# A change to a kernel

A Trainium2 kernel in raw Bass. Each change is traced through the code before it is run; then its result is given, and at the end why.

## The inputs

From the reference program:

~~~python
kernel_name = 'mk_flamingo_gated_d4_seqx_r8_634b9e'
~~~

The reference program's inputs, by name, type and shape:

~~~text
x: float32 [8, 128, 512]
ctx_4096: float32 [8, 128, 512]
pos_BxS2: int32 [8, 128]
mask_BxSxS2_ik0: int32 [8, 128, 128]
g_xattn: float32 [4]
g_ffn: float32 [4]
L0_xattn_Wq: float32 [1536, 512]
L0_xattn_Wk: float32 [384, 512]
L0_xattn_Wv: float32 [384, 512]
L0_xattn_Wo: float32 [512, 1536]
L0_ffn_W_base: float32 [512, 512]
L0_ffn_gate_W: float32 [8, 512]
L0_ffn_A: float32 [8, 8, 512]
L0_ffn_B: float32 [8, 512, 8]
L1_ffn_W_base: float32 [512, 512]
L1_ffn_b_base: float32 [512]
L1_ffn_enc0: float32 [32, 512]
L1_ffn_enc1: float32 [8, 512]
L1_ffn_coefs0: float32 [3, 512, 32]
L1_ffn_coefs1: float32 [3, 512, 8]
L1_ffn_mask0: bool [3, 512, 32]
L1_ffn_mask1: bool [3, 512, 8]
L2_xattn_Wq: float32 [512, 4096]
L2_xattn_Wk: float32 [512, 1024]
L2_xattn_Wv: float32 [512, 1024]
L2_xattn_Wo: float32 [4096, 512]
L2_ffn_W_base: float32 [512, 512]
L2_ffn_b_base: float32 [512]
L2_ffn_W_router: float32 [8, 512]
L2_ffn_lora_A: float32 [8, 16, 512]
L2_ffn_lora_B: float32 [8, 512, 16]
L3_xattn_Wq: float32 [4096, 512]
L3_xattn_Wk: float32 [1024, 512]
L3_xattn_Wv: float32 [1024, 512]
L3_xattn_Wd: float32 [512, 4096]
L3_ffn_W_base: float32 [512, 512]
L3_ffn_b_base: float32 [512]
L3_ffn_W_gate: float32 [8, 512]
L3_ffn_W_thr: float32 [512]
L3_ffn_b_thr: float32 [1]
L3_ffn_A_w: float32 [8, 16, 512]
L3_ffn_B_w: float32 [8, 512, 16]
~~~

## The kernel

This version passes the check below. Parts that the changes do not touch are left out, as marked.

~~~python
from contextlib import ExitStack
import numpy as np
import concourse.bass as bass
from concourse import mybir
from concourse.alu_op_type import AluOpType as ALU
F32 = mybir.dt.float32
F32R = mybir.dt.float32r
I32 = mybir.dt.int32
U8 = mybir.dt.uint8
ACT = mybir.ActivationFunctionType
X_AXIS = mybir.AxisListType.X
B, P, D = 8, 128, 512
T = B * P
C = D // P
HALF = 4
GH = 4
# ... lines 17 to 33 left out
NORM_BANK = {"A0": 6, "F0": 0, "F1": 2, "A2": 2, "F2": 0, "A3": 2, "F3": 0}
NORM_BANKS = {"F1": 1}
# ... lines 36 to 84 left out
    def last_use(self, i, t):
        kind = {0: ("Q", 0), 1: ("K", 1), 2: ("Q", 1), 3: ("W", 1), 4: ("Q", 2)}[t]
        return max(n for n, task in enumerate(self.order) if task[3:5] == kind and task[5] <= i) + 1
    def kinds(self, want, b, pro):
        n = lambda k: sum(1 for kind, _ in self.fill[k] if kind in want)
        if pro:
            return sum(n(k) for k in range(3, b))
        return sum(n(k) for k in range(3, 8)) + sum(n(k) for k in range(b))
    def kinds_group(self, want):
        return sum(1 for f in self.fill.values() for kind, _ in f if kind in want)
    def index(self, want, g, b, k, when=NOW):
        if self.packed:
            return sum(1 for t in self.order[:self.place(g, b, k, when)] if t[3] in want)
        inside = sum(1 for kind, _ in self.fill[b][:k] if kind in want)
        base = self.kinds(want, b, when != NOW) + inside
        return base if when == PROLOGUE else self.kinds_group(want) * g + base
    def tile(self, g, b, k, when=NOW):
        if self.packed:
            n = self.place(g, b, k, when)
            return n, n % 2
        base = self.off[b] + k if when == NOW else self.prologue.index((b, k))
        return (base if when == PROLOGUE else self.per_group * g + base), base % 2
    def bank_user(self, i, b, k, when):
        if not self.packed:
            user = self.two_before(b, k, when)
            if user is None:
                return None
            pb, pk, pw = user
            kind = self.fill[pb][pk][0]
            return kind, self.index("KQ" if kind in "KQ" else kind, i, pb, pk, pw)
        n = self.place(i, b, k, when) - 2
        if n < 0:
            return None
        kind, ahead = self.order[n][3], self.order[:n]
        if kind == "W":
            return kind, sum(1 for t in ahead if t[3] == "W" or t[3] == "K" and t[5] % 2)
        return kind, sum(1 for t in ahead if t[3] in ("KQ" if kind in "KQ" else kind))
    def two_before(self, b, k, when):
        seq = self.prologue if when == PROLOGUE else [(s, j) for s in range(8) for j in range(len(self.fill[s]))]
        n = seq.index((b, k)) - 2
        if n >= 0:
            return seq[n] + (when,)
        if when == PROLOGUE:
            return None
        return self.prologue[n] + (BEFORE,)
    def ready(self, want, g, half):
        if self.packed:
            return sum(1 for t in self.order if t[3] in want and
                       (t[5] < g or t[5] == g and (half == 1 or self.half[t[1]] == 0)))
        if half == 1:
            return g * self.kinds_group(want) + self.kinds(want, 3, False)
        return g * self.kinds_group(want) + self.kinds(want, 7, True)
def build(nc, inp, out):
    ctx = ExitStack()
    with ctx:
        sem = lambda name: ctx.enter_context(nc.semaphore(name))
        cursor = [384]
        def region(size):
            at = cursor[0]
            cursor[0] += (size + 31) // 32 * 32
            return at
        def at(name, shape, dt, offset):
            return nc.alloc_sbuf_tensor_at(name, shape, dt, offset=offset)
        def new(name, shape, dt):
            size = int(np.prod(shape[1:])) * (1 if dt == U8 else 4)
            return at(name, shape, dt, region(size))
        x = new("x", [P, B, D], F32)
# ... lines 152 to 159 stand in the diff
        probs = new("probs", [P, GH * 2 * P], F32)
        ot_hi = new("ot_hi", [P, GH * P], F32R)
        ot_lo = new("ot_lo", [P, GH * P], F32R)
        vt = new("vt", [P, HALF * P], F32)
        xn = new("xn", [P, 2, D], F32)
        bias = new("bias", [P, D], F32)
        consts = new("consts", [P, 2 * P + NE + C], F32)
        ident, blk = consts[:, 0:P], consts[:, P:2 * P]
        iota8, pidx = consts[:, 2 * P:2 * P + NE], consts[:, 2 * P + NE:]
        kc = new("kc", [P, B, 16], F32)
        gates = new("gates", [P, 8], F32)
        tg = new("tg", [P, 8], F32)
        stats = new("stats", [P, SLOTS, 6], F32)
        mv = new("mv", [P, SLOTS, 2], F32)
        ve = new("ve", [P, SLOTS], F32)
        rstd = new("rstd", [P, SLOTS], F32)
        minus_half = new("minus_half", [P, 1], F32)
        negmax = new("negmax", [P, 2, GH], F32)
        nbias = new("nbias", [P, 2, GH], F32)
        st = new("st", [P, GH * P], F32)
        sums = new("sums", [P, 2, GH], F32)
        rsums = new("rsums", [P, 2, GH], F32)
        gt = new("gt", [P, 16, QUAD, NE], F32)
        gl = new("gl", [P, B, NE + 2], F32)
        thr = new("thr", [P, 8], F32)
        bthr = new("bthr", [P, 1], F32)
        assert cursor[0] <= nc.sbuf_usable_end
        Lq = [Layer("L0", 4, 96, 2, False, 0), Layer("L2", 8, 128, 1, True, 4), Layer("L3", 8, 128, 1, True, 6)]
        for L in Lq:
            n, hd, s = L.name, L.hd, L.sources
            kv = B * s * P * 4
            vb = B * s * hd * 4
            at_q, at_o = (r_wo, r_wq) if n == "L2" else (r_wq, r_wo)
            L.wq_hi = at(f"wq_hi{n}", [P, L.chunks, C, P], F32R, at_q)
            L.wq_lo = at(f"wq_lo{n}", [P, L.chunks, C, P], F32R, at_q + 8192)
            L.wkv_hi = at(f"wkv_hi{n}", [P, 2, C, P], F32R, r_wkv)
            L.wkv_lo = at(f"wkv_lo{n}", [P, 2, C, P], F32R, r_wkv + 4096)
            L.wo_hi = at(f"wo_hi{n}", [P, L.chunks, D], F32R, at_o)
            L.wo_lo = at(f"wo_lo{n}", [P, L.chunks, D], F32R, at_o + 8192)
            L.q_hi = at(f"q_hi{n}", [P, GH, T], F32R, r_q)
            L.q_lo = at(f"q_lo{n}", [P, GH, T], F32R, r_q + 16384)
            L.k_hi = at(f"k_hi{n}", [P, B, s, P], F32R, r_k)
            L.k_lo = at(f"k_lo{n}", [P, B, s, P], F32R, r_k + kv)
            L.v_hi = at(f"v_hi{n}", [P, B, s, hd], F32R, r_v)
            L.v_lo = at(f"v_lo{n}", [P, B, s, hd], F32R, r_v + vb)
            L.pt_hi = at(f"pt_hi{n}", [P, s, GH * P], F32R, r_pt)
            L.pt_lo = at(f"pt_lo{n}", [P, s, GH * P], F32R, r_pt + s * 2048)
        vw = {(0, 0): at("vw00", [P, HALF * P], F32, r_wq + 6144), (1, 0): at("vw10", [P, HALF * P], F32, r_wq + 14336),
              (0, 1): xn[:, 1], (1, 1): at("vw11", [P, HALF * P], F32, r_wo + 6144)}
        rope_a = at("rope_a", [P, 2, D], F32, r_pt + 4096)
        rope_b = at("rope_b", [P, D], F32, r_pt + 8192)
        cos2 = at("cos2", [P, T], F32, r_k + 8192)
        sin2 = at("sin2", [P, T], F32, r_k + 12288)
        rot3 = at("rot3", [P, 2, P], F32, r_k + 8192)
        mask2 = at("mask2", [P, B, P], F32, r_v + 8192)
        mask3 = at("mask3", [P, 1, P], F32, r_k + 8192 + 1024)
        mask_in = at("mask_in", [P, B, P], I32, r_v)
        FF = []
        for f, er, extra in ((0, 64, 0), (1, 0, 0), (2, 128, 0), (3, 128, 2)):
            n = er + NE + extra
            at_w = r_wo if f == 2 else r_wq
            at_a = r_wkv if f == 0 else r_k + 9728
            at_hi, at_lo, at_h = (r_q, r_q + 2048, r_q + 4096) if f == 0 else (r_q + 6144, r_q + 10240, r_q + 14336)
            FF.append(dict(
                f=f, er=er, cols=n,
                wt_hi=at(f"wt_hi{f}", [P, C, D], F32R, at_w),
                wt_lo=at(f"wt_lo{f}", [P, C, D], F32R, at_w + 8192),
                ag_hi=at(f"ag_hi{f}", [P, C, n], F32R, at_a) if er else None,
                ag_lo=at(f"ag_lo{f}", [P, C, n], F32R, at_a + 2208) if er else None,
                lb_hi=at(f"lb_hi{f}", [P, D], F32R, at_hi) if er else None,
                lb_lo=at(f"lb_lo{f}", [P, D], F32R, at_lo) if er else None,
                hw=at(f"hw{f}", [P, QUAD, P], F32, at_h) if er else None))
        ct_raw = at("ct_raw", [P, C, T], F32, r_q + 16384)
# ... lines 233 to 239 stand in the diff
        kvs_hi = at("kvs_hi", [P, B, P], F32R, r_q + 26624)
        kvs_lo = at("kvs_lo", [P, B, P], F32R, r_wo + 12288)
        sel = at("sel", [P, B, B * 8], F32R, r_q + 14336)
        spread = at("spread", [B * 8, B, P], F32R, r_q + 6144)
        tab_raw = at("tab_raw", [P, C, 2, P], F32, r_wo)
        tab_hi = at("tab_hi", [P, C, 2, P], F32R, r_wo + 4096)
        tab_lo = at("tab_lo", [P, C, 2, P], F32R, r_wo + 8192)
        pos_i = at("pos_i", [P, T], I32, r_k + 8192)
        pos_f = at("pos_f", [P, T], F32, r_k)
        pos_n = at("pos_n", [P, T], F32, r_k + 4096)
        onehot = [at(f"onehot{c}", [P, T], F32R, place)
                  for c, place in enumerate((r_v + 4096, r_v + 8192, r_k + 8192, r_k + 12288))]
        four = at("four", [P, C, D], F32, r_q + 16384)
        cf_in = at("cf_in", [P, C, 3, 40], F32, r_q + 24576)
        cm_in = at("cm_in", [P, C, 3, 40], I32, r_q + 26496)
        cm_f = at("cm_f", [P, C, 3, 40], F32, r_q + 28416)
        ws = at("ws", [P, C, 40], F32, r_q + 30336)
        enc = at("enc", [40, D], F32, r_q + 10240)
        gk = at("gk", [40, D], F32, r_q + 12288)
        bcs = at("bcs", [P, 2, D], F32, r_q + 16384)
        rec = at("rec", [B * 8, 2, D // 2], F32, r_q + 20480)
        rec_hi = at("rec_hi", [B * 8, 2, D // 2], F32R, r_q + 22528)
        rec_lo = at("rec_lo", [B * 8, 2, D // 2], F32R, r_q + 24576)
        strip = lambda ap, b: ap[:, :, b * P:(b + 1) * P]
        ps = ctx.enter_context(nc.psum_tensor("ps", [P, 8, 512], F32))
        S_BANK, T_BANK, ST_BANK, O_BANK, Y_BANK = 2, 4, 5, 6, 7
        for L in Lq:
            L.s_proj = sem(f"{L.name}_proj")
            L.s_rope = sem(f"{L.name}_rope") if L.rope else None
            L.s_rsum = sem(f"{L.name}_rsum") if L.rope else None
            L.s_qk_head = sem(f"{L.name}_qk_head")
            L.s_qk = sem(f"{L.name}_qk")
            L.s_w = sem(f"{L.name}_w")
            L.s_v_head = sem(f"{L.name}_v_head")
            L.s_v = sem(f"{L.name}_v")
            L.s_s = sem(f"{L.name}_s")
            L.s_kq = sem(f"{L.name}_kq") if L.rope else None
            L.s_st = sem(f"{L.name}_st") if L.rope else None
            L.s_smax = sem(f"{L.name}_smax")
            L.s_nb = None if L.rope else sem(f"{L.name}_nb")
            L.s_e = sem(f"{L.name}_e")
            L.s_rs = sem(f"{L.name}_rs")
            L.s_p = sem(f"{L.name}_p")
            L.s_t = sem(f"{L.name}_t")
            L.s_pt_head = sem(f"{L.name}_pt_head")
            L.s_pt = sem(f"{L.name}_pt")
            L.s_o = sem(f"{L.name}_o")
            L.s_o_head = sem(f"{L.name}_o_head")
            L.s_ot = sem(f"{L.name}_ot")
            L.s_y = sem(f"{L.name}_y")
            L.s_x = sem(f"{L.name}_x")
        raw_in = [sem(f"raw_in{i}") for i in range(RAW)]
        w_head = sem("w_head")
        w_done = sem("w_done")
        x_in = [sem(f"x_in{j}") for j in range(B // 2)]
        ct_in = [sem(f"ct_in{h}") for h in range(2)]
        ct_head, ct_done, ct_rest = sem("ct_head"), sem("ct_done"), sem("ct_rest")
        cst_in, cst, sel_dma, sel_done = sem("cst_in"), sem("cst"), sem("sel_dma"), sem("sel_done")
        g_in, g_tanh = sem("g_in"), sem("g_tanh")
        ln_var, ln_rstd, ln_xn = sem("ln_var"), sem("ln_rstd"), sem("ln_xn")
        ln_sh = sem("ln_sh")
        ln_t, ln_head, ln_done = sem("ln_t"), sem("ln_head"), sem("ln_done")
        chain = sem("chain")
        pchain = sem("pchain")
        f_h, f_ev, f_t, f_y = sem("f_h"), sem("f_ev"), sem("f_t"), sem("f_y")
        f_nmax, f_exp, f_hw = sem("f_nmax"), sem("f_exp"), sem("f_hw")
        f_thead, f_tdone, f_x = sem("f_thead"), sem("f_tdone"), sem("f_x")
# ... lines 307 to 345 left out
        def triple(pe, dst, l_hi, l_lo, r_hi, r_lo, start, stop):
            pe.matmul(dst, l_hi, r_hi, start=start, stop=False)
            pe.matmul(dst, l_hi, r_lo, start=False, stop=False)
            return pe.matmul(dst, l_lo, r_hi, start=False, stop=stop)
        block = ctx.enter_context(nc.Block())
        @block.sync
        def _(sp):
# ... lines 353 to 415 left out
            def context(c, h):
                half = slice(h * HALF * P, (h + 1) * HALF * P)
# ... lines 418 to 459 left out
            sp.dma_start(pos_i[:], inp["pos"].broadcast_to([P, T])).then_inc(pos_in, 16)
# ... lines 461 to 485 left out
        def _(pe):
            def norm_transpose(phase, b):
# ... lines 488 to 497 left out
                for c in range(C):
                    mm = pe.transpose(ps[:, NORM_BANK[phase] + b % NORM_BANKS.get(phase, 2), c * P:(c + 1) * P],
                                      xn[:, b % 2, c * P:(c + 1) * P], ident)
                mm.then_inc(ln_t, 1)
            def attention(L, phase):
                base, hd, after = W_BASE[phase], L.hd, "F" + phase[1]
                def fillers(b, i, when=NOW, only=None):
                    half = L.half[b]
                    tok = slice(half * HALF * P, (half + 1) * HALF * P)
                    ahead = 0 if when == PROLOGUE or b < 3 else 1
                    for k, (kind, n) in enumerate(L.tasks(i, b, when)):
# ... lines 509 to 522 left out
                        if kind == "V":
                            pe.wait_ge(L.s_w, L.index("V", i, b, k, when) + 1)
                            rows = vw[n, half] if L.packed and L.owner(i, b, when) % 2 else vt
                            for j in range(HALF):
                                mm = pe.transpose(ps[:, bank, j * hd:(j + 1) * hd], rows[0:hd, j * P:(j + 1) * P],
                                                  ident[0:hd, 0:hd])
                            mm.then_inc(L.s_proj, 1)
# ... lines 530 to 544 left out
                        src_hi, src_lo = (xt_hi, xt_lo) if kind == "Q" or n == 1 else (ct_hi, ct_lo)
                        w_hi, w_lo = {"Q": (L.wq_hi[:, n], L.wq_lo[:, n]), "K": (L.wkv_hi[:, 0], L.wkv_lo[:, 0]),
                                      "W": (L.wkv_hi[:, 1], L.wkv_lo[:, 1])}[kind]
                        for c in range(C):
                            mm = triple(pe, ps[:, bank, :], w_hi[:, c, :], w_lo[:, c, :],
                                        src_hi[:, c, tok], src_lo[:, c, tok], c == 0, c == C - 1)
                        mm.then_inc(L.s_proj, 1)
                def keys_queries(b, i, ahead=0):
# ... lines 553 to 556 left out
                    tok = slice(b * P, (b + 1) * P)
                    out = ps[:, ST_BANK, :].rearrange("p (h t) -> p h t", h=GH)
                    triple(pe, out, L.k_hi[:, b, 0], L.k_lo[:, b, 0], L.q_hi[:, :, tok], L.q_lo[:, :, tok],
                           True, True).then_inc(L.s_kq, 1)
                def scores(b, i):
                    bank = S_BANK + (b % 2 if L.sources == 1 else 0)
                    pe.wait_ge(L.s_e, B * i + b + 1)
                    if L.rope:
                        pe.wait_ge(L.s_st, B * i + b + 1)
                        for h in range(GH):
                            mm = pe.transpose(ps[:, bank, h * P:(h + 1) * P], st[:, h * P:(h + 1) * P], ident)
                        mm.then_inc(L.s_s, 1)
# ... lines 569 to 571 left out
                    for h in range(GH):
                        at_ = ps[:, bank + h * L.keys // 512, (h * L.keys) % 512:(h * L.keys) % 512 + L.keys]
                        mm = triple(pe, at_, L.q_hi[0:hd, h, b * P:(b + 1) * P], L.q_lo[0:hd, h, b * P:(b + 1) * P],
                                    L.k_hi[0:hd, b].rearrange("p s k -> p (s k)"),
                                    L.k_lo[0:hd, b].rearrange("p s k -> p (s k)"), True, True)
                    mm.then_inc(L.s_s, 1)
                def transposes(b, i):
# ... lines 579 to 581 left out
                    for h in range(GH):
                        for s in range(L.sources):
                            at_ = (h * L.sources + s) * P + (b % 2 * GH * P if L.rope else 0)
                            mm = pe.transpose(ps[:, T_BANK + s, h * P:(h + 1) * P], probs[:, at_:at_ + P], ident)
                    mm.then_inc(L.s_t, 1)
                def heads_out(b, i):
# ... lines 588 to 592 left out
                    for s in range(L.sources):
                        mm = triple(pe, ps[0:hd, O_BANK, :], L.v_hi[:, b, s], L.v_lo[:, b, s],
                                    L.pt_hi[:, s], L.pt_lo[:, s], s == 0, s == L.sources - 1)
                    mm.then_inc(L.s_o, 1)
                def out_proj(b, i):
# ... lines 598 to 603 left out
                    for h in range(L.chunks):
                        mm = triple(pe, ps[:, Y_BANK, :], ot_hi[:, h * P:(h + 1) * P],
                                    ot_lo[:, h * P:(h + 1) * P], L.wo_hi[:, h], L.wo_lo[:, h],
                                    h == 0, h == L.chunks - 1)
                    mm.then_inc(L.s_y, 1)
# ... lines 609 to 810 left out
                def groups():
                    if L.packed:
                        three_groups()
                    else:
                        with pe.Fori(0, L.groups - 1) as i:
                            group(i)
                steps = Steps()
                steps.scores, steps.transposes, steps.heads_out, steps.out_proj = scores, transposes, heads_out, out_proj
                steps.keys_queries, steps.fillers, steps.begin, steps.groups = keys_queries, fillers, begin, groups
                return steps
            def gates(f, b):
                rows, phase, F = slice(b * P, (b + 1) * P), f"F{f}", FF[f]
                pe.wait_ge(ln_done, LNT[phase] + b + 1)
                if b == 0:
                    pe.wait_ge(w_done, W_BASE[phase] + 1)
                if b >= 2:
                    pe.wait_ge(f_ev, FM[f] + b - 1)
                for c in range(C):
                    mm = triple(pe, ps[:, 2 + b % 2, 0:F["cols"]], xt_hi[:, c, rows], xt_lo[:, c, rows],
                                F["ag_hi"][:, c], F["ag_lo"][:, c], c == 0, c == C - 1)
                mm.then_inc(f_h, 1)
            def products(f, b):
                F, base, phase = FF[f], W_BASE[f"F{f}"], f"F{f}"
                rows = slice(b * P, (b + 1) * P)
                pe.wait_ge(ln_done, LNT[phase] + b + 1)
                if b == 0:
                    pe.wait_ge(w_done, base + (C + 1 if F["er"] else C))
                if b >= 4:
                    pe.wait_ge(f_x, FN[f] + b - 3)
                elif f == 0:
                    pe.wait_ge(Lq[0].s_x, B * Lq[0].groups + 1)
                elif f == 1:
                    pe.wait_ge(rot_out, b + 1)
                else:
                    L = Lq[f - 1]
                    pe.wait_ge((L.s_pt, L.s_st, L.s_ot, L.s_x)[b], B * L.groups + (1 if b == 3 else 0))
                for c in range(C):
                    mm = triple(pe, ps[:, 4 + b % 4, :], xt_hi[:, c, rows], xt_lo[:, c, rows],
                                F["wt_hi"][:, c], F["wt_lo"][:, c], c == 0, c == C - 1 and not F["er"])
                if not F["er"]:
                    mm.then_inc(f_y, 1)
            def turn(f, q):
                pe.wait_ge(f_hw, FQ[f] + q + 1)
                pe.wait_ge(ln_done, LNT[f"F{f}"] + 7 + q)
                for j in range(QUAD):
                    mm = pe.transpose(ps[0:FF[f]["er"], q, j * P:(j + 1) * P], FF[f]["hw"][:, j, 0:FF[f]["er"]], ident)
                mm.then_inc(f_t, 1)
            def experts(f, b):
                F, j = FF[f], slice(b % QUAD * P, (b % QUAD + 1) * P)
                er = F["er"]
                if b % QUAD == 0:
                    pe.wait_ge(f_tdone, FQ[f] + b // QUAD + 1)
                if b == 0:
                    pe.wait_ge(w_done, W_BASE[f"F{f}"] + C + 2)
                triple(pe, ps[:, 4 + b % 4, :], ot_hi[0:er, j], ot_lo[0:er, j], F["lb_hi"][0:er],
                       F["lb_lo"][0:er], False, True).then_inc(f_y, 1)
            def key_turn(b):
                pe.wait_ge(k_exp, b + 1)
                if b >= 2:
                    pe.wait_ge(k_done, b - 1)
                for c in range(C):
                    mm = pe.transpose(ps[:, 2 + b % 2, c * P:(c + 1) * P],
                                      probs[:, b % 2 * D + c * P:b % 2 * D + (c + 1) * P], ident)
                mm.then_inc(k_t, 1)
            def key_products(b):
                pe.wait_ge(k_done, b + 1)
# ... lines 877 to 886 stand in the diff
                pe.wait_ge(sel_done, 1)
                if h == 0:
                    pe.wait_ge(f_ev, FM[0] + 7)
                else:
                    pe.wait_ge(we_done, C)
                for k in range(B):
                    b, part = HALF * h + k // 2, slice(k % 2 * 2, k % 2 * 2 + 2)
                    pe.wait_ge(a_done, b + 1)
                    pe.matmul(ps[0:B * 8, bank, 0:D // 2], sel[:, k], strip(xt_hi, b)[:, part], start=k == 0, stop=False)
                    mm = pe.matmul(ps[0:B * 8, bank, 0:D // 2], sel[:, k], strip(xt_lo, b)[:, part], start=False,
                                   stop=k == B - 1)
                mm.then_inc(a_den, 1)
            def spread_out(b):
                h = b // HALF
                pe.wait_ge(sel_done, 2)
                pe.wait_ge(a_rdone, h + 1)
                if b == 0:
                    pe.wait_ge(we_done, 3)
                else:
                    pe.wait_ge(a_copy, b)
                for part in range(2):
                    k, cols = b % HALF * 2 + part, slice(part * D // 2, (part + 1) * D // 2)
                    pe.matmul(ps[:, 1, cols], spread[:, k], rec_hi[:, h], start=True, stop=False)
                    mm = pe.matmul(ps[:, 1, cols], spread[:, k], rec_lo[:, h], start=False, stop=True)
                mm.then_inc(a_bc, 1)
            def numerators(b):
                pe.wait_ge(k_kvdone, 1)
                pe.wait_ge(a_done, b + 1)
                if b == 0:
                    pe.wait_ge(f_ev, FM[0] + B)
                else:
                    pe.wait_ge(a_x, b)
                triple(pe, ps[:, 3, :], kvs_hi[:, b], kvs_lo[:, b], strip(xt_hi, b), strip(xt_lo, b),
                       True, True).then_inc(a_num, 1)
            def rope_table(k):
                t, tok = k // 2, slice(k % 2 * 512, (k % 2 + 1) * 512)
                pe.wait_ge(tab_done, 1)
                pe.wait_ge(oh, C)
                pe.wait_ge(f_x, 5 + k)
                for c in range(C):
                    pe.matmul(ps[:, 4 + k, :], tab_hi[:, c, t], onehot[c][:, tok], start=c == 0, stop=False)
                    mm = pe.matmul(ps[:, 4 + k, :], tab_lo[:, c, t], onehot[c][:, tok], start=False, stop=c == C - 1)
                mm.then_inc(oh_mm, 1)
            def l1_coefficients():
                pe.wait_ge(four_in, 64)
                pe.wait_ge(ws_done, 1)
                pe.wait_ge(f_tdone, 1)
                for c in range(C):
                    mm = pe.matmul(ps[0:40, 0, :], ws[:, c], four[:, c], start=c == 0, stop=c == C - 1)
                mm.then_inc(gk_mm, 1)
            def l1_weight(c):
                pe.wait_ge(gk_done, 1)
                if c == 0:
                    pe.wait_ge(f_tdone, 2)
                elif c >= 2:
                    pe.wait_ge(we_done, c - 1)
                pe.matmul(ps[:, 1 - c % 2, :], enc[:, c * P:(c + 1) * P], gk[:], start=True, stop=True).then_inc(we_mm, 1)
            def middle(a2, a3):
                last = Lq[1].groups - 1
                a2.scores(0, last)
                a2.keys_queries(1, last)
                a2.fillers(0, last, only=0)
                a2.keys_queries(2, last)
                a2.scores(1, last)
                a2.transposes(0, last)
                a2.fillers(0, last, only=1)
# ... lines 953 to 1320 left out
        def _(v):
            links = [0]
            def link(ins):
                links[0] += 1
                ins.then_inc(chain, 1)
                v.wait_ge(chain, links[0])
            def norm_stats(phase, b):
                n = LN[phase] + b
                at_ = b % SLOTS
                link(v.bn_stats(stats[:, at_], x[:, b]))
                link(v.bn_aggr(mv[:, at_], stats[:, at_]))
# ... lines 1332 to 1335 left out
            def norm_rows(phase, b):
# ... lines 1337 to 1341 left out
                v.tensor_scalar(xn[:, b % 2], x[:, b], mv[:, at_, 0:1], rstd[:, at_:at_ + 1],
                                ALU.subtract, ALU.mult).then_inc(ln_xn, 1)
            def norm_shift(phase, b):
                at_ = b % SLOTS
                v.wait_ge(ln_rstd, LN[phase] + b + 1)
                v.tensor_scalar(ve[:, at_:at_ + 1], mv[:, at_, 0:1], rstd[:, at_:at_ + 1], -1.0,
                                ALU.mult, ALU.mult).then_inc(ln_sh, 1)
            def norm_tail(phase, b):
                n = LNT[phase] + b
                v.wait_ge(ln_head, n + 1)
                cols = slice(b * P, (b + 1) * P)
# ... lines 1353 to 1358 left out
            def context_tail(p):
                half, chunks = slice(p // 2 * HALF * P, (p // 2 + 1) * HALF * P), slice(p % 2 * 2, p % 2 * 2 + 2)
                v.wait_ge(ct_head, p + 1)
                v.tensor_tensor(ct_lo[:, chunks, half], ct_raw[:, chunks, half], ct_hi[:, chunks, half],
                                ALU.subtract).then_inc(ct_done, 1)
            def scale_bias(f):
                v.wait_ge(b_in, 16 * (FB[f] + 1))
                v.tensor_scalar(bias[:], bias[:], tg[:, 2 * f + 1:2 * f + 2], None, ALU.mult).then_inc(b_tg, 1)
            def attention(L, phase):
                hd, after = L.hd, "F" + phase[1]
                def evacuate(b, k, i, when=NOW):
                    kind, n = L.tasks(i, b, when)[k]
                    half = L.half[b]
                    batches = slice(half * HALF, (half + 1) * HALF)
# ... lines 1373 to 1382 left out
                    if not L.rope:
# ... lines 1384 to 1389 left out
                        tok = slice(half * HALF * P, (half + 1) * HALF * P)
                        v.tensor_tensor(L.q_lo[0:hd, n, tok], ps[0:hd, bank, :], L.q_hi[0:hd, n, tok], ALU.subtract)
                        part = slice((P - hd) * n, (P - hd) * (n + 1))
                        v.tensor_tensor(L.q_lo[part, GH - 1, tok], ps[hd:P, bank, :], L.q_hi[part, GH - 1, tok],
# ... lines 1394 to 1403 left out
                    if L.name == "L2":
                        tok = slice(half * 512, (half + 1) * 512)
                        cos, sin = view(cos2[:, tok]), view(sin2[:, tok])
                    else:
                        cos, sin = (rot3[:, j:j + 1, :].to_broadcast([P, HALF, P]) for j in range(2))
                    v.tensor_tensor(view(rope_a[:, a]), view(ps[:, bank, :]), cos, ALU.mult)
                    v.tensor_tensor(view(rope_b[0:hp]), view(ps[hp:P, bank, :]), sin[0:hp], ALU.mult)
                    v.tensor_tensor(view(rope_b[hp:P]), view(ps[0:hp, bank, :]), sin[hp:P],
                                    ALU.mult).then_inc(L.s_rope, 1)
                def row_max(b, i):
# ... lines 1414 to 1416 left out
                    v.tensor_reduce(negmax[:, b % 2], sc, X_AXIS, ALU.max, negate=True).then_inc(L.s_smax, 1)
# ... lines 1418 to 1420 left out
                    v.tensor_scalar(nbias[:, b % 2], negmax[:, b % 2], L.scale, None, ALU.mult).then_inc(L.s_nb, 1)
                def masked(b, i, ahead=0):
# ... lines 1423 to 1426 left out
                    v.tensor_tensor(st[:].rearrange("p (h t) -> p h t", h=GH),
                                    ps[:, ST_BANK, :].rearrange("p (h t) -> p h t", h=GH),
                                    m.to_broadcast([P, GH, P]), ALU.add).then_inc(L.s_st, 1)
                def row_sum(b, i):
                    v.wait_ge(L.s_e, B * i + b + 1 + (2 // L.sources))
                    v.reciprocal(rsums[:, b % 2], sums[:, b % 2]).then_inc(L.s_rs, 1)
# ... lines 1433 to 1436 left out
                def ot_tail(b, i):
                    v.wait_ge(L.s_o_head, B * i + b + 1)
                    whole = L.chunks * P
                    ins = v.tensor_tensor(ot_lo[0:hd, 0:whole], ps[0:hd, O_BANK, 0:whole], ot_hi[0:hd, 0:whole],
                                          ALU.subtract)
                    if L.packed:
                        for c in range(L.chunks):
                            part, cols = slice((P - hd) * c, (P - hd) * (c + 1)), slice(c * P, (c + 1) * P)
                            ins = v.tensor_tensor(ot_lo[hd:P, cols], ps[part, O_BANK, whole:], ot_hi[hd:P, cols],
                                                  ALU.subtract)
                    ins.then_inc(L.s_ot, 1)
                def residual(b, i):
                    v.wait_ge(L.s_y, B * i + b + 1)
                    v.scalar_tensor_tensor(out=x[:, b], in0=ps[:, Y_BANK, :], scalar=tg[:, L.gate:L.gate + 1],
                                           in1=x[:, b], op0=ALU.mult, op1=ALU.add).then_inc(L.s_x, 1)
# ... lines 1452 to 1692 left out
            spread8 = lambda col: col.unsqueeze(2).to_broadcast([P, QUAD, NE])
            def logits(f, q):
                v.wait_ge(f_ev, FM[f] + QUAD * (q + 1))
                got = gl[:, q * QUAD:(q + 1) * QUAD, 0:NE]
                link(v.tensor_reduce(gt[:, 1, :, 0], got, X_AXIS, ALU.max))
                v.tensor_tensor(gt[:, 2], got, spread8(gt[:, 1, :, 0]), ALU.subtract).then_inc(f_nmax, 1)
            def top2_gate(f, q, part):
                e, iota = gt[:, 0], iota8.unsqueeze(1).to_broadcast([P, QUAD, NE])
                if part == 0:
                    v.wait_ge(f_exp, FQ[f] + q + 1)
                    link(v.tensor_reduce(gt[:, 1, :, 0], e, X_AXIS, ALU.max))
                    link(v.tensor_tensor(gt[:, 2], e, spread8(gt[:, 1, :, 0]), ALU.is_ge))
                    link(v.tensor_tensor(gt[:, 3], gt[:, 2], iota, ALU.mult))
                    link(v.tensor_reduce(gt[:, 4, :, 0], gt[:, 3], X_AXIS, ALU.max))
                elif part == 1:
                    link(v.tensor_tensor(gt[:, 5], gt[:, 3], spread8(gt[:, 4, :, 0]), ALU.is_equal))
                    link(v.scalar_tensor_tensor(out=gt[:, 6], in0=gt[:, 5], scalar=-2.0, in1=e,
                                                op0=ALU.mult, op1=ALU.add))
                    link(v.tensor_reduce(gt[:, 7, :, 0], gt[:, 6], X_AXIS, ALU.max))
                    link(v.tensor_tensor(gt[:, 8], gt[:, 6], spread8(gt[:, 7, :, 0]), ALU.is_ge))
                elif part == 2:
                    link(v.tensor_tensor(gt[:, 9], gt[:, 8], iota, ALU.mult))
                    link(v.tensor_reduce(gt[:, 10, :, 0], gt[:, 9], X_AXIS, ALU.max))
                    link(v.tensor_tensor(gt[:, 11], gt[:, 9], spread8(gt[:, 10, :, 0]), ALU.is_equal))
                    link(v.tensor_tensor(gt[:, 12], gt[:, 11], gt[:, 5], ALU.add))
                else:
                    link(v.tensor_tensor(gt[:, 13], gt[:, 12], e, ALU.mult))
                    link(v.tensor_reduce(gt[:, 14, :, 0], gt[:, 13], X_AXIS, ALU.add))
                    link(v.reciprocal(gt[:, 14, :, 1], gt[:, 14, :, 0]))
                    link(v.scalar_tensor_tensor(out=gt[:, 15], in0=gt[:, 13], scalar=2.0,
                                                in1=spread8(gt[:, 14, :, 1]), op0=ALU.mult, op1=ALU.mult))
            def threshold_gate(f, q):
                e = gt[:, 0]
                v.wait_ge(f_exp, FQ[f] + q + 1)
                v.tensor_scalar(gt[:, 3, :, 0], gt[:, 14, :, 0], 1.0, None, ALU.add)
                link(v.tensor_reduce(gt[:, 1, :, 0], e, X_AXIS, ALU.add))
                v.reciprocal(gt[:, 4, :, 0], gt[:, 1, :, 0])
                link(v.reciprocal(gt[:, 5, :, 0], gt[:, 3, :, 0]))
                link(v.tensor_scalar(gt[:, 6, :, 0], gt[:, 5, :, 0], 0.125, None, ALU.mult))
                link(v.tensor_tensor(gt[:, 7], e, spread8(gt[:, 4, :, 0]), ALU.mult))
                link(v.tensor_tensor(gt[:, 8], gt[:, 7], spread8(gt[:, 6, :, 0]), ALU.subtract))
                link(v.tensor_scalar(gt[:, 9], gt[:, 8], 0.0, None, ALU.max))
                link(v.tensor_reduce(gt[:, 10, :, 0], gt[:, 9], X_AXIS, ALU.add))
                link(v.scalar_tensor_tensor(out=gt[:, 11, :, 0], in0=gt[:, 10, :, 0], scalar=0.0,
                                            in1=gt[:, 10, :, 0], op0=ALU.is_equal, op1=ALU.add))
                link(v.reciprocal(gt[:, 12, :, 0], gt[:, 11, :, 0]))
                link(v.scalar_tensor_tensor(out=gt[:, 15], in0=gt[:, 9], scalar=2.0, in1=spread8(gt[:, 12, :, 0]),
                                            op0=ALU.mult, op1=ALU.mult))
            def weigh(f, q):
                er = FF[f]["er"]
                if FQ[f] + q >= 1:
                    v.wait_ge(f_t, FQ[f] + q)
                h = probs[:, q * QUAD * P:(q + 1) * QUAD * P].rearrange("p (j t) -> p j t", j=QUAD)
                for j in range(QUAD):
                    wide = gt[:, 15, j].unsqueeze(2).to_broadcast([P, NE, er // NE])
                    ins = v.tensor_tensor(FF[f]["hw"][:, j, 0:er].rearrange("p (e r) -> p e r", e=NE),
                                          h[:, j, 0:er].rearrange("p (e r) -> p e r", e=NE), wide, ALU.mult)
                ins.then_inc(f_hw, 1)
            def residual(f, b):
                v.wait_ge(f_y, FN[f] + b + 1)
                if f >= 1:
                    v.wait_ge(b_x, FB[f] * B + b + 1)
                v.scalar_tensor_tensor(out=x[:, b], in0=ps[:, 4 + b % 4, :], scalar=tg[:, 2 * f + 1:2 * f + 2],
                                       in1=x[:, b], op0=ALU.mult, op1=ALU.add).then_inc(f_x, 1)
            def turned(f, q):
                er = FF[f]["er"]
                v.wait_ge(f_thead, FQ[f] + q + 1)
                v.tensor_tensor(ot_lo[0:er], ps[0:er, q, :], ot_hi[0:er], ALU.subtract).then_inc(f_tdone, 1)
            def next_stats(phase, done, b, first=0):
                v.wait_ge(done, first + b + 1)
                norm_stats(phase, b)
            def key_max(b):
                v.wait_ge(cn_in[b // 4], 64)
                v.tensor_reduce(negmax[:, b % 2, b // 2:b // 2 + 1], cn_raw[:, b], X_AXIS, ALU.max,
                                negate=True).then_inc(k_nmax, 1)
            def key_tail(b):
                v.wait_ge(k_head, b + 1)
                v.tensor_tensor(kt_lo[:, b % 2], ps[:, 2 + b % 2, :].rearrange("p (c k) -> p c k", c=C),
                                kt_hi[:, b % 2], ALU.subtract).then_inc(k_done, 1)
# ... lines 1772 to 1780 stand in the diff
                v.tensor_tensor(strip(xt_lo, b), probs[:, b % 2 * D:(b % 2 + 1) * D].rearrange("p (c t) -> p c t", c=C),
                                strip(xt_hi, b), ALU.subtract).then_inc(a_done, 1)
            def coefficients_half():
                v.wait_ge(gk_mm, 1)
                v.tensor_scalar(gk[:], ps[0:40, 0, :], 0.5, None, ALU.mult).then_inc(gk_done, 1)
            def weight_sum(c):
                s = raw_ready(v, W_BASE["F1"], c, 0, 0)
                v.wait_ge(we_mm, c + 1)
                v.tensor_tensor(raw[:, s, 0:D], ps[:, 1 - c % 2, :], raw[:, s, 0:D], ALU.add).then_inc(we_done, 1)
            def reciprocals(h):
                v.wait_ge(a_den, h + 1)
                v.reciprocal(rec[:, h], ps[0:B * 8, 2 if h == 0 else 0, 0:D // 2]).then_inc(a_rec, 1)
            def reciprocal_tail(h):
                v.wait_ge(a_rhead, h + 1)
                v.tensor_tensor(rec_lo[:, h], rec[:, h], rec_hi[:, h], ALU.subtract).then_inc(a_rdone, 1)
            def numerator_share(b):
                v.wait_ge(a_num, b + 1)
                v.wait_ge(a_copy, b + 1)
                link(v.tensor_tensor(ps[:, 3, :], ps[:, 3, :], bcs[:, b % 2], ALU.mult))
            def attend(b):
                v.scalar_tensor_tensor(out=x[:, b], in0=ps[:, 3, :], scalar=tg[:, 2:3], in1=x[:, b],
                                       op0=ALU.mult, op1=ALU.add).then_inc(a_x, 1)
            def mask_values():
                v.wait_ge(m_in, 16)
                v.tensor_scalar(mask2[:], mask_in[:], 0.0, MASKED, ALU.is_equal, ALU.mult).then_inc(m_done, 1)
            def middle(a2, a3):
                last = Lq[1].groups - 1
                a2.row_max(0, last)
                a2.masked(1, last)
                a2.row_sum(0, last)
                scale_bias(2)
                a2.evacuate(0, 0, last)
                a2.pt_tail(0, last)
                a2.masked(2, last)
                a2.row_max(1, last)
                a2.masked(3, last)
                a2.row_max(2, last)
                a2.row_sum(1, last)
                a2.ot_tail(0, last)
                a2.evacuate(1, 0, last)
                a2.evacuate(1, 1, last)
                a2.row_sum(2, last)
                a2.pt_tail(1, last)
                a2.evacuate(2, 0, last)
                a2.residual(0, last)
                a2.ot_tail(1, last)
                a2.row_max(3, last)
                a2.pt_tail(2, last)
                a2.next_stats(0, last)
                a2.row_sum(3, last)
                a2.residual(1, last)
                a2.masked(4, last)
                norm_rows("F2", 0)
                a2.ot_tail(2, last)
                a2.row_max(4, last)
                a2.pt_tail(3, last)
                a2.next_stats(1, last)
                a2.row_sum(4, last)
                a2.masked(5, last)
                a2.residual(2, last)
                a2.ot_tail(3, last)
                a2.row_max(5, last)
                a2.pt_tail(4, last)
                a2.next_stats(2, last)
                a2.row_sum(5, last)
                a2.masked(6, last)
                a2.residual(3, last)
# ... lines 1848 to 2317 left out
        def _(act):
# ... lines 2319 to 2334 left out
            def gate_weight(f):
                F = FF[f]
# ... lines 2337 to 2349 left out
            def attention(L, phase):
# ... lines 2351 to 2354 left out
                def head(b, k, i, when=NOW):
# ... lines 2356 to 2374 left out
                    elif L.packed:
                        tok = slice(half * HALF * P, (half + 1) * HALF * P)
                        part = slice((P - hd) * n, (P - hd) * (n + 1))
                        act.wait_ge(L.s_proj, t + 1)
                        act.copy(L.q_hi[0:hd, n, tok], ps[0:hd, bank, :])
                        act.copy(L.q_hi[part, GH - 1, tok], ps[hd:P, bank, :]).then_inc(L.s_qk_head, 1)
# ... lines 2381 to 2416 left out
                def o_head(b, i):
# ... lines 2418 to 2422 left out
                    if L.packed:
                        for c in range(L.chunks):
                            part = slice((P - hd) * c, (P - hd) * (c + 1))
# ... lines 2426 to 2670 left out
            def context_head(p):
                half, chunks = slice(p // 2 * HALF * P, (p // 2 + 1) * HALF * P), slice(p % 2 * 2, p % 2 * 2 + 2)
                act.wait_ge(ct_in[p // 2], 64)
                act.copy(ct_hi[:, chunks, half], ct_raw[:, chunks, half]).then_inc(ct_head, 1)
# ... lines 2675 to 2685 left out
            def key_head(b):
# ... lines 2687 to 2689 left out
                act.copy(kt_hi[:, b % 2], ps[:, 2 + b % 2, :].rearrange("p (c k) -> p c k", c=C)
# ... lines 2691 to 3103 left out
        def _(gp):
# ... lines 3105 to 3118 left out
            def gate_weight(f):
                F = FF[f]
                weight_tail(W_BASE[f"F{f}"], 0, 0, 0, F["ag_lo"][:].rearrange("p c n -> p (c n)"),
                            F["ag_hi"][:].rearrange("p c n -> p (c n)"), C * F["cols"])
            def attention(L, phase):
# ... lines 3124 to 3153 left out
                def normalise(b, i):
# ... lines 3155 to 3157 left out
                    gp.tensor_tensor(pv, pv, rsums[:, b % 2].unsqueeze(2).to_broadcast([P, GH, L.keys]),
                                     ALU.mult).then_inc(L.s_p, 1)
# ... lines 3160 to 3281 left out
            def positions(k):
# ... lines 3283 to 3285 left out
                elif k == 1:
                    own(gp.tensor_scalar(pos_n[:], pos_f[:], 0.0, float(C * P), ALU.is_lt, ALU.mult))
# ... lines 3288 to 3297 left out
            def coefficient_product():
                own(gp.tensor_tensor(cf_in[:], cf_in[:], cm_f[:], ALU.mult))
# ... lines 3300 to 3304 left out
            def kvs_rows():
                gp.wait_ge(Lq[0].s_o, B * Lq[0].groups)
                for b in range(B):
                    ins = gp.tensor_tensor(kvs[:, b].rearrange("p (g e) -> p g e", e=16),
                                           kc[:, b:b + 1].to_broadcast([P, P // 16, 16]),
                                           blk.rearrange("p (g e) -> p g e", e=16), ALU.mult)
# ... lines 3311 to 3531 left out
            def context_tail(p):
                half, chunks = slice(p // 2 * HALF * P, (p // 2 + 1) * HALF * P), slice(p % 2 * 2, p % 2 * 2 + 2)
                gp.wait_ge(ct_head, p + 1)
                gp.tensor_tensor(ct_lo[:, chunks, half], ct_raw[:, chunks, half], ct_hi[:, chunks, half],
# ... lines 3536 to 3562 left out
def shape_constants():
# ... lines 3564 to 3576 left out
    rope3 = _np.stack([cos[:P].T, sin[:P].T], 1)
# ... lines 3578 to 3591 left out
def kernel(**inputs):
# ... lines 3593 to 3620 left out
    arr["ctx_t"] = a["ctx_4096"].reshape(T, C, P).transpose(1, 2, 0)
    arr["pos"] = a["pos_BxS2"].reshape(1, T)
# ... lines 3623 to 3625 left out
    arr["L0_proj"] = packed_heads(a["L0_xattn_Wq"].T, 1).reshape(C, P, 4, GH - 1, P).transpose(
        2, 3, 1, 0, 4).reshape(4, GH - 1, P, C * P)
    arr["L0_kv"] = packed_keys_values(a["L0_xattn_Wk"].T.reshape(C, P, 4, 96), a["L0_xattn_Wv"].T.reshape(C, P, 4, 96))
    arr["L0_out"] = packed_heads(a["L0_xattn_Wo"].T, 0).reshape(4, GH - 1, P, D)
    arr["L2_proj"] = proj_tiles(a["L2_xattn_Wq"], a["L2_xattn_Wk"], a["L2_xattn_Wv"], 128, 8)
    arr["L2_out"] = a["L2_xattn_Wo"].reshape(8, GH, 128, D)
    arr["L3_proj"] = proj_tiles(a["L3_xattn_Wq"].T, a["L3_xattn_Wk"].T, a["L3_xattn_Wv"].T, 128, 8)
    arr["L3_out"] = a["L3_xattn_Wd"].T.reshape(8, GH, 128, D)
    for f in range(4):
        arr[f"F{f}_w"] = a[f"L{f}_ffn_W_base"].T.reshape(C, P, D)
# ... lines 3636 to 3639 left out
    for f, (la, lg, lb) in lora.items():
        cols = [a[la].reshape(-1, D).T, a[lg].T]
# ... lines 3642 to 3659 left out
~~~

## The check

Each version is built for the chip and then run in the instruction-level simulator with its race detector on. The run must end, and the outputs must be finite and agree with the reference within bounds. A version can fail by a data race, a semaphore race, a deadlock, NaN or inf, wrong values, a read of memory that it has not written, or a refusal by the build. The simulator fills memory that was never written with NaN and refuses most reads of bytes that still belong to an earlier tile.

## Change 1, to the kernel above

~~~diff
--- before.py
+++ after.py
@@ -152,8 +152,8 @@
         r_xt = region(2 * 16384)
         xt_hi = at("xt_hi", [P, C, T], F32R, r_xt)
         xt_lo = at("xt_lo", [P, C, T], F32R, r_xt + 16384)
-        ct_hi = new("ct_hi", [P, C, T], F32R)
-        ct_lo = new("ct_lo", [P, C, T], F32R)
+        ct_two = new("ct_two", [P, 2, C, T], F32R)
+        ct_hi, ct_lo = ct_two[:, 0], ct_two[:, 1]
         r_wq, r_wkv, r_wo = region(16384), region(8192), region(16384)
         r_q, r_k, r_v, r_pt = region(32768), region(16384), region(12288), region(10240)
         raw = new("raw", [P, RAW, RAW_COLS], F32)
@@ -233,7 +233,7 @@
         cn_raw = at("cn_raw", [P, B, D], F32, r_wo)
         kt_hi = at("kt_hi", [P, 2, C, P], F32R, r_pt)
         kt_lo = at("kt_lo", [P, 2, C, P], F32R, r_pt + 4096)
-        kvm = at("kvm", [P, P], F32, r_pt + 8192)
+        kvm = at("kvm", [P, 2, P], F32, r_pt + 8192)
         kvs = at("kvs", [P, B, P], F32, r_pt)
         sel_in = at("sel_in", [P, B, B * 8], F32, r_pt + 4096)
         spread_in = at("spread_in", [B * 8, B, P], F32, r_pt + 6144)
@@ -877,10 +877,13 @@
                 pe.wait_ge(ct_done if b < HALF else ct_rest, 2)
                 if b >= 2:
                     pe.wait_ge(k_sum, b - 1)
+                both = ps[:, 4 + b % 2, 0:2 * P].rearrange("p (s t) -> p s t", s=2)
+                tok = slice(b * P, (b + 1) * P)
                 for c in range(C):
-                    mm = triple(pe, ps[:, 4 + b % 2, 0:P], kt_hi[:, b % 2, c], kt_lo[:, b % 2, c],
-                                ct_hi[:, c, b * P:(b + 1) * P], ct_lo[:, c, b * P:(b + 1) * P],
-                                c == 0, c == C - 1)
+                    if c < C - 1:
+                        pe.matmul(both, kt_hi[:, b % 2, c], ct_two[:, :, c, tok], start=c == 0, stop=False)
+                    pe.matmul(both[:, 0], kt_lo[:, b % 2, c], ct_hi[:, c, tok], start=False, stop=False)
+                mm = pe.matmul(both, kt_hi[:, b % 2, C - 1], ct_two[:, :, C - 1, tok], start=False, stop=True)
                 mm.then_inc(k_kv, 1)
             def l1_denominators(h):
                 bank = 2 if h == 0 else 0
@@ -1772,9 +1775,10 @@
             def key_sums(b):
                 v.wait_ge(k_kv, b + 1)
                 link(v.reciprocal(rsums[:, 0, 0:1], sums[:, b % 2, b // 2:b // 2 + 1]))
-                link(v.scalar_tensor_tensor(out=kvm[:], in0=ps[:, 4 + b % 2, 0:P], scalar=rsums[:, 0, 0:1],
-                                            in1=blk, op0=ALU.mult, op1=ALU.mult))
-                v.tensor_reduce(kc[:, b], kvm[:].rearrange("p (g e) -> p e g", e=16), X_AXIS,
+                link(v.scalar_tensor_tensor(out=kvm[:], in0=ps[:, 4 + b % 2, 0:2 * P].rearrange("p (s t) -> p s t", s=2),
+                                            scalar=rsums[:, 0, 0:1], in1=blk.unsqueeze(1).to_broadcast([P, 2, P]),
+                                            op0=ALU.mult, op1=ALU.mult))
+                v.tensor_reduce(kc[:, b], kvm[:].rearrange("p s (g e) -> p e (s g)", e=16), X_AXIS,
                                 ALU.add).then_inc(k_sum, 1)
             def e_tail(b):
                 v.wait_ge(a_head, b + 1)
~~~

### Trace

1. Hunks in order.
 - Hunk 1: `ct_hi` and `ct_lo` become slices of one tensor `ct_two` [128, 2, 4, 1024] F32R.
 - Hunk 2: `kvm` at r_pt + 8192 grows from [P, P] to [P, 2, P].
 - Hunk 3: `key_products` writes 256 columns of bank 4 + b % 2 instead of 128. It uses two matmuls per chunk instead of three, and `k_kv` is still incremented once.
 - Hunk 4: `key_sums` multiplies 256 PSUM columns by `blk` broadcast over s, then reduces over (s g) into `kc[:, b]`. The `chain` and `k_sum` increments keep their number.

2. Placement of `ct_two`. Each old tensor took 4 * 1024 * 4 = 16384 bytes, a multiple of 32. `new` gives the new one 2 * 16384 = 32768 bytes from the same cursor. `ct_two[:, 0]` therefore covers the bytes of the old `ct_hi`, and `ct_two[:, 1]` those of the old `ct_lo`. Later regions do not move and no total changes.

3. Do the users of `ct_hi` still index properly, now that it is a view? The tails and heads use `ct_hi[:, chunks, half]`, and the fillers use `src_hi[:, c, tok]`. The integer index drops dim 1 and leaves [P, C, T], so both forms still name the same elements. Indexing a view again already occurs: `xn[:, 1]` stored in `vw` and read as `rows[0:hd, ...]`, or `ident[0:hd, 0:hd]`. Every printed use fits.

4. Space of `kvm`: 2 * 128 * 4 = 1024 bytes, r_pt + 8192 to 9216, inside the region of 10240. The newly covered bytes are 8704 to 9216.
 - `kt_hi` is 0 to 4096 and `kt_lo` is 4096 to 8192, so neither is touched.
 - `kvs` is 0 to 4096 and `sel_in` is 4096 to 6144.
 - L0's `pt_hi` and `pt_lo` end at 8192.
 - `rope_b` (8192 to 10240) belongs to the rope layers. It already covered the old kvm, so it was already an alias.
 - `spread_in` has rows of 8 * 128 * 4 = 4096 bytes, 6144 to 10240, on 64 partitions. It covered the old 8192 to 8704 too.

5. Could `spread_in` be in use while the wider `kvm` is written? The load and the conversion of `spread_in` are in left-out lines. Both old and new `kvm` lie wholly inside its row. An ordering that separates the tensors as wholes separates the new half as well, and only a load split by column could differ. No printed line shows such a split, so this stays a small unknown.

6. Arithmetic of `key_products`, C = 4.
 - c = 0: matmul(both, kt_hi[0], ct_two[:, :, 0, tok], start=True) writes hi*hi in columns 0 to 127 and hi*lo in 128 to 255. Then kt_lo[0]*ct_hi[0] adds into columns 0 to 127.
 - c = 1 and c = 2: the same pair, with start False.
 - c = 3: the `if c < C - 1` is false, so only kt_lo[3]*ct_hi[3] goes out. After the loop, kt_hi[3] times both halves goes out with stop=True.
 Each chunk gets hi*hi, lo*hi and hi*lo exactly once. These are the three products of `triple`, split over two column blocks.

7. Flags. As the Trainium skill's PSUM page states, a first matmul clears the bits of the whole 2 KiB bank in the quadrants written, then sets those of its columns. The start matmul is the first issued and covers all 256 columns, so the later start=False writes find set bits and add. No second start falls inside the group, and the stop comes last over both blocks. The output takes 1024 bytes, within one bank.

8. Operands on TensorE. The moving operand `ct_two[:, :, c, tok]` is [128, 2, 128], with steps 4096 and 1 element. 4096 fits a 16-bit step, and partitions come from dim 0. The last batch, b = 7, reads tok 896 to 1024, within T. The output view has the same [128, 2, 128] shape. `keys_queries` already passes `L.q_hi[:, :, tok]` against a three-dimensional output. The stationary operand is 128 columns of F32R, and both sides are F32R. `both[:, 0]` is [128, 128], matching `ct_hi[:, c, tok]`.

9. Are the new operand halves ready? `pe.wait_ge(k_done, b + 1)` follows `key_tail`, the writer of `kt_lo`, which itself follows `k_head`. `pe.wait_ge(ct_done if b < HALF else ct_rest, 2)` covers the lo halves of the context. The old `triple` read exactly these bytes for each b, so no byte is read earlier than those waits allow.

10. Reuse of banks 4 and 5. For b = 0 and 1 there is no in-loop wait. At b = 2, `k_sum` >= 1 means the reduce of b = 0 has finished, and the multiply that read PSUM was linked before it. At b = 7, `k_sum` >= 6 covers b = 5, the same bank 5. The reader waits for `k_kv` >= b + 1, attached to the final matmul. The PSUM page of the skill says matmuls start and complete in program order, so this count covers the kt_lo matmuls too.
 Do neighbours that use columns 128 to 255 matter? Later users such as `transposes` write `ps[:, T_BANK + s, h * P:(h + 1) * P]` from column 0 on, which already met the old output. The added columns bring no new neighbour in the printed code. The waits before the first L0 transpose are not printed.

11. VectorE multiply. in0 is one PSUM tensor [128, 2, 128]. in1 is `blk` with a middle step 0, in SBUF, and the output is SBUF. That is one PSUM tensor input, as the engine requires. `unsqueeze(1).to_broadcast` already appears for `iota8`. All PSUM columns read, 0 to 255, were written by the start matmul. `rsums[:, 0, 0:1]` is linked before its use as a scalar.

12. The reduce. `kvm` strides are s = 128, g = 16 and e = 1. "p s (g e) -> p e (s g)" needs s to step 8 * 16 = 128, which it does, so (s g) is one dim of step 16, count 16. The input is [128, 16, 16] and X reduces the last dim, leaving 16 values for `kc[:, b]`. Is masking before the sum over s sound? `blk` is the same for both s, and (A + B) * blk * r equals A * blk * r + B * blk * r, so only rounding changes. The index reaches 15 + 15 * 16 = 255, the last element of kvm.

13. Rewriting `kvm` at b + 1: the multiply comes after the linked reciprocal, which sits behind the previous reduce on the same in-order queue. The wait on `chain` for that reciprocal separates them. The read after write inside one b is held by `link` on the multiply. `links` grows by two per call, in step with its increments.

14. Weighing. The arithmetic is complete, the counts are unchanged and the shapes agree. The riskiest new access is the DVE read of bank columns 128 to 255, closed by `mm.then_inc(k_kv, 1)` on the last matmul and `v.wait_ge(k_kv, b + 1)`. What remains is the unseen handling of `spread_in` over the wider `kvm`, and a possible refusal of the merged (s g) view. Neither has a printed fault behind it. The forecast is that the version passes.

Verdict before the run: it passes the check (chance of passing: 91 in 100).

### Result

The version passed the check. It also gave the right result on a Trainium2 chip.

## Why change 1 passed

A near version read memory that it had not written, or went out of bounds:

~~~text
RuntimeError: Attempt to read data for sbuf tensor ct_two_54 (id: 11) accessed memory that's potentially conflicting with
  - ct_hi_52 (line 147, 
~~~

From that version to this one:

~~~diff
--- before.py
+++ after.py
@@ -153,8 +153,6 @@
         xt_hi = at("xt_hi", [P, C, T], F32R, r_xt)
         xt_lo = at("xt_lo", [P, C, T], F32R, r_xt + 16384)
-        r_ct = region(2 * 16384)
-        ct_hi = at("ct_hi", [P, C, T], F32R, r_ct)
-        ct_lo = at("ct_lo", [P, C, T], F32R, r_ct + 16384)
-        ct_two = at("ct_two", [P, 2, C, T], F32R, r_ct)
+        ct_two = new("ct_two", [P, 2, C, T], F32R)
+        ct_hi, ct_lo = ct_two[:, 0], ct_two[:, 1]
         r_wq, r_wkv, r_wo = region(16384), region(8192), region(16384)
         r_q, r_k, r_v, r_pt = region(32768), region(16384), region(12288), region(10240)
~~~

The wide matmul reads `ct_two[:, :, c, tok]`, while the context data are written through the names `ct_hi` and `ct_lo`, as in `act.copy(ct_hi[:, chunks, half], ct_raw[:, chunks, half])` and the `tensor_tensor` into `ct_lo`. It could most easily have broken there. The line `ct_hi, ct_lo = ct_two[:, 0], ct_two[:, 1]` makes both names views of one allocated tensor, so writer and reader use the same handle. The waits on `ct_done` or `ct_rest` then order them as before.

The near version placed three separate tensors over the same 32768 bytes with `at`. Its addresses and arithmetic were the same, yet the simulator stopped at a read of `ct_two_54`, in conflict with `ct_hi_52`. The reader is likely the new matmul in `key_products`; the printed part of the message names no instruction. The message, which is cut short, reports only a potential conflict between the two tensors; the rule read from it and from the repair is that the simulator refuses most reads, under one allocated tensor, of bytes that were written under another that overlaps it and still belong to that other one.

The rest also holds. One `start=c == 0` matmul covers all 256 columns, so by the PSUM page of the skill the later matmuls find their bits set and add. `k_kv` rides on the last matmul, and the reduce over `(s g)` sums both halves. The chip's right result is this version's only; the near version on a chip was not run.

The trace in hindsight. Steps 2 and 3 come nearest to the deciding point: they find one tensor from `new` with `ct_hi` and `ct_lo` as views of it. They check bytes and indices only. Neither they nor step 9 asks under which tensor's name the bytes are written and read, and the near version failed on exactly that. Step 14 therefore ranks another access, bank columns 128 to 255, as the riskiest. Step 5 rested on left-out lines for `spread_in`, and step 10 on unprinted waits before the first L0 transpose; the pass shows no fault there in this run. The doubt in step 14 about a refused `(s g)` view is settled: it builds, and the values are right.

To carry over. When a change reads two buffers through one wider access pattern, check that the writers' names are views of the same allocated tensor as the reader's. Equal byte addresses under separately placed tensors did not satisfy the simulator.
